# A change to a kernel

A Trainium2 kernel in raw Bass. Each change is traced through the code before it is run; then its result is given, and at the end why.

## The inputs

From the reference program:

~~~python
kernel_name = 'mk_decoder_postln_d1_seqx_r4_e58c83'
~~~

The reference program's inputs, by name, type and shape:

~~~text
x: float32 [4, 512, 512]
ctx_2048: float32 [4, 1601, 512]
mask_BxS2_bk0: bool [4, 1601]
L0_attn_Wq: float32 [512, 512]
L0_attn_Wk: float32 [512, 512]
L0_attn_Wv: float32 [512, 512]
L0_attn_Wo: float32 [512, 512]
L0_ffn_gate_w: float32 [16, 512]
L0_ffn_expert_bias: float32 [16]
L0_ffn_w_gate: float32 [16, 256, 512]
L0_ffn_w_up: float32 [16, 256, 512]
L0_ffn_w_down: float32 [16, 512, 256]
L0_ffn_sw_gate: float32 [256, 512]
L0_ffn_sw_up: float32 [256, 512]
L0_ffn_sw_down: float32 [512, 256]
~~~

## The kernel

This version passes the check below. Parts that the changes do not touch are left out, as marked.

~~~python
from contextlib import ExitStack
import numpy as np
import concourse.bass as bass
from concourse import mybir
F32 = mybir.dt.float32
F32R = mybir.dt.float32r
BF16 = mybir.dt.bfloat16
U8 = mybir.dt.uint8
U32 = mybir.dt.uint32
ALU = mybir.AluOpType
ACT = mybir.ActivationFunctionType
AX = mybir.AxisListType.X
P = 128
B, T, D = 4, 512, 512
NH, HD = 16, 32
M = 1601
E, I, TOPK = 16, 256, 4
EPS = 1e-5
MASKED = -1e30
TT = T // P
NT = B * TT
DC = D // P
IC = I // P
HG = NH * HD // P
GH = NH // HG
QK = 2 * GH * HD
GW = QK + GH * HD
MQ = 402
# ... lines 29 to 32 left out
WE = 2 * DC * I + IC * D
PASSES = ((0, 0), (0, 1), (1, 0))
def self_attention(nc, sem, rows, xT, x, wqkvT, woT, rope):
    with ExitStack() as ctx:
        def sb(name, shape, dt=F32):
            return ctx.enter_context(nc.sbuf_tensor(name, shape, dt))
        x_raw = sb("x_raw", [P, DC, T])
        x_sp = sb("x_sp", [P, 2, DC, T], F32R)
        wqkv = sb("wqkv", [P, 2, DC, HG * GW], F32R)
        wo = sb("wo", [P, 2, HG, D], F32R)
        cos_t = sb("cos_t", [P, TT, GW - QK])
        sin_t = sb("sin_t", [P, TT, GW - QK])
        qk_cos = sb("qk_cos", [P, 2, TT, GH * HD])
        qk_sin = sb("qk_sin", [P, 2, TT, GH * HD])
        qk_sp = sb("qk_sp", [P, 2, TT, GH, 3, HD], F32R)
        v = sb("v", [P, 2, TT, GH * HD])
        q_st = sb("q_st", [P, GH, T], F32R)
        k_st = sb("k_st", [P, GH, T], F32R)
        p_t = sb("p_t", [P, GH, TT * (TT + 1) // 2 * P])
        row_max = sb("row_max", [P, TT, GH])
        neg_max = sb("neg_max", [P, TT, GH, 32], F32R)
        o_f = sb("o_f", [P, T])
        o_sp = sb("o_sp", [P, 2, HG, T], F32R)
        ident_f = sb("ident_f", [P, P])
        ident_r = sb("ident_r", [P, P], F32R)
        ident_b = sb("ident_b", [P, P], BF16)
        mask_qk = sb("mask_qk", [P, P], BF16)
        mask_kq = sb("mask_kq", [P, P], BF16)
        ones = sb("ones", [P, HD])
        proj_ps = ctx.enter_context(nc.psum_tensor("proj_ps", [P, 4, 512], F32))
        score_ps = ctx.enter_context(nc.psum_tensor("score_ps", [P, 2, 512], F32))
# ... lines 64 to 75 stand in the diff
        max_stacked_a, max_stacked_v = sem("max_stacked_a"), sem("max_stacked_v")
        scored_t, exped, summed = sem("scored_t"), sem("exped"), sem("summed")
        den_inv, o_scaled, o_hi, o_lo = sem("den_inv"), sem("o_scaled"), sem("o_hi"), sem("o_lo")
        out_proj, res_added = sem("out_proj"), sem("res_added")
        NG = B * HG
# ... lines 81 to 87 stand in the diff
                    body(0, hg, hg == 0, False)
                with eng.Fori(1, B - 1) as b:
                    for hg in range(HG):
                        body(b, hg, False, False)
                for hg in range(HG):
                    body(B - 1, hg, False, hg == HG - 1)
                finish()
            return run
# ... lines 96 to 112 stand in the diff
                    sp.dma_start(x_raw[:, :, :], xT[b]).then_inc(x_in, 16)
            @block.gpsimd
            def _(pool):
                nc.gpsimd.memset(ident_f[:, :], 1.0).then_inc(const_pool, 1)
                nc.gpsimd.memset(ident_b[:, :], 1.0).then_inc(const_pool, 1)
                nc.gpsimd.memset(mask_qk[:, :], 0.0).then_inc(const_pool, 1)
# ... lines 119 to 123 left out
                                            base=0, pattern=[[-1, P]], channel_multiplier=1).then_inc(const_pool, 1)
                nc.gpsimd.affine_select(out=mask_qk[:, :], in_=mask_qk[:, :], compare_op=ALU.is_ge, fill=MASKED,
                                        base=0, pattern=[[-1, P]], channel_multiplier=1).then_inc(const_pool, 1)
                nc.gpsimd.affine_select(out=mask_kq[:, :], in_=mask_kq[:, :], compare_op=ALU.is_ge, fill=MASKED,
                                        base=0, pattern=[[1, P]], channel_multiplier=-1).then_inc(const_pool, 1)
                def lo_x(b):
# ... lines 130 to 142 stand in the diff
                                            ALU.subtract).then_inc(o_lo, 1)
                def group(b, hg, first, last):
                    g = b * HG + hg
# ... lines 146 to 166 stand in the diff
                    nc.scalar.activation(x_sp[:, 0, :, :], x_raw[:, :, :], ACT.Copy).then_inc(x_hi, 1)
                def keep_v(g, par):
                    act.wait_ge(projected, g * TT + TT)
# ... lines 170 to 184 stand in the diff
                        act.wait_ge(out_proj, g)
                    nc.scalar.activation(o_sp[:, 0, hg, :], o_f[:, :], ACT.Copy).then_inc(o_hi, 1)
                def group(b, hg, first, last):
                    g = b * HG + hg
                    act.wait_ge(scored_t, g * GH * TT)
                    for h in range(GH):
                        act.wait_ge(turned, g * 2 * GH + 2 * h + 1)
                        nc.scalar.activation(q_st[0:3 * HD, h, :], proj_ps[0:3 * HD, 2 * h % 4, :],
                                             ACT.Copy).then_inc(q_stacked, 1)
                    if not first:
                        hi_out(g - 1, (hg - 1) % HG)
                    act.wait_ge(max_turned, g + 1)
                    for h in range(0, GH, 2):
                        nc.scalar.activation(q_st[3 * HD:P, h, :], den_ps[32 * h:32 * h + 32, :],
                                             ACT.Copy).then_inc(max_stacked_a, 1)
                    act.wait_ge(summed, g)
                    for kc in range(TT):
                        w = T - kc * P
                        for h in range(GH):
                            n = kc * GH + h
                            act.wait_ge(scored_t, g * GH * TT + n + 1)
# ... lines 206 to 220 stand in the diff
                dve.wait_ge(const_pool, 9)
                nc.vector.tensor_copy(ident_r[:, :], ident_f[:, :]).then_inc(const_ready, 1)
                nc.vector.memset(neg_max[:, :, :, :].bitcast(F32), 0.0).then_inc(const_ready, 1)
# ... lines 224 to 240 stand in the diff
                                                ALU.mult).then_inc(roped, 1)
                        swapped = proj_ps[:, :, part].rearrange("p t (n two) -> p t n two", two=2)[:, :, :, ::-1]
# ... lines 243 to 262 stand in the diff
                    for h in range(GH):
# ... lines 264 to 273 stand in the diff
                            dve.wait_ge(scored, g * GH * TT + n + 1)
                            if n == 0:
# ... lines 276 to 281 stand in the diff
                                            ALU.mult).then_inc(max_hi, 1)
                    dve.wait_ge(max_hi, g + 1)
# ... lines 284 to 289 stand in the diff
                                              ).then_inc(max_stacked_v, 1)
# ... lines 291 to 296 stand in the diff
                rotate(0)
                dve.wait_ge(rows_in, 16)
                groups(group, finish)(dve)
            @block.tensor
            def _(pe):
                products = [(tt, c, n) for tt in range(TT) for c in range(DC) for n in range(3)]
                def project(g, hg, start, stop):
                    for tt, c, n in products[start:stop]:
                        xs, ws = PASSES[n]
                        mm = nc.tensor.matmul(proj_ps[:, tt, 0:GW], x_sp[:, xs, c, tt * P:(tt + 1) * P],
                                              wqkv[:, ws, c, hg * GW:(hg + 1) * GW],
                                              start=(c == 0 and n == 0), stop=(c == DC - 1 and n == 2))
                        if c == DC - 1 and n == 2:
# ... lines 310 to 322 stand in the diff
                def scores(g, qt, half):
                    w = (qt + 1) * P
                    for h in range(2 * half, 2 * half + 2):
                        n = qt * GH + h
                        if qt == 0:
# ... lines 328 to 331 left out
                        else:
                            pe.wait_ge(exped, g * GH * TT)
                        wide = max(w, 2 * P)
                        nc.tensor.matmul(score_ps[:, n % 2, 0:wide], q_st[0:3 * HD, h, qt * P:w],
                                         k_st[0:3 * HD, h, 0:wide], start=True, stop=False)
                        nc.tensor.matmul(score_ps[:, n % 2, w - P:w], ident_b[:, :], mask_qk[:, :],
                                         start=False, stop=True).then_inc(scored, 1)
                def scores_t(g, kc, half):
                    q0 = min(kc * P, T - 2 * P)
                    for h in range(2 * half, 2 * half + 2):
                        n = kc * GH + h
                        if kc == 0 and h % 2 == 0:
                            pe.wait_ge(max_stacked_a, g * (GH // 2) + h // 2 + 1)
                        if kc == 0 and h % 2 == 1:
                            pe.wait_ge(max_stacked_v, g * (GH // 2) + h // 2 + 1)
                        if n >= 2:
                            pe.wait_ge(exped, g * GH * TT + n - 1)
                        nc.tensor.matmul(score_ps[:, n % 2, q0:T], k_st[:, h, kc * P:(kc + 1) * P],
                                         q_st[:, h, q0:T], start=True, stop=False)
                        nc.tensor.matmul(score_ps[:, n % 2, kc * P:(kc + 1) * P], ident_b[:, :],
                                         mask_kq[:, :], start=False, stop=True).then_inc(scored_t, 1)
                def values(g, hg, kc):
                    pe.wait_ge(exped, g * GH * TT + (kc + 1) * GH)
                    for h in range(GH):
                        nc.tensor.matmul(o_ps[h * HD:(h + 1) * HD, kc * P:T], v[:, hg % 2, kc, h * HD:(h + 1) * HD],
                                         p_t[:, h, p_at[kc]:p_at[kc] + T - kc * P],
                                         start=(kc == 0), stop=(kc == TT - 1))
                def weight_sums(g, kc):
                    for h in range(GH):
                        mm = nc.tensor.matmul(den_ps[h * HD:(h + 1) * HD, kc * P:T], ones[:, :],
                                              p_t[:, h, p_at[kc]:p_at[kc] + T - kc * P],
                                              start=(kc == 0), stop=(kc == TT - 1))
# ... lines 364 to 373 stand in the diff
                            mm = nc.tensor.transpose(proj_ps[0:3 * HD, n % 4, tt * P:(tt + 1) * P].bitcast(F32R),
# ... lines 375 to 383 stand in the diff
                    for n in range(2 * TT):
                        scores(g, n // 2, n % 2)
                        if n == 1 and not last:
                            pe.wait_ge(q_stacked, g * GH + GH)
# ... lines 388 to 400 stand in the diff
                    scores_t(g, 0, 0)
                    if not last:
                        project(g + 1, (hg + 1) % HG, at + 7, len(products))
                    scores_t(g, 0, 1)
                    for kc in range(1, TT):
                        scores_t(g, kc, 0)
                        values(g, hg, kc - 1)
                        scores_t(g, kc, 1)
                        weight_sums(g, kc - 1)
                    values(g, hg, TT - 1)
                    weight_sums(g, TT - 1).then_inc(summed, 1)
                pe.wait_ge(const_ready, 3)
                pe.wait_ge(w_lo, W_LOADS)
                pe.wait_ge(x_lo, 1)
                project(0, 0, 0, len(products))
                groups(group, lambda: project_out(B - 1))(pe)
def layer_norm(nc, sem, ctx, rows, name):
# ... lines 418 to 432 left out
    def root(act, b):
        mine = slice(b * TT, b * TT + TT)
        act.wait_ge(eps_set, 1)
        act.wait_ge(aggregated, b * TT + TT)
        nc.scalar.activation(rstd[:, mine], mean_var[:, mine, 1], ACT.Sqrt, bias=eps[:, 0:1]).then_inc(rooted, 1)
    def normalise(dve, b):
        mine = slice(b * TT, b * TT + TT)
        dve.wait_ge(aggregated, b * TT + TT)
        nc.vector.tensor_scalar(half_v[:, mine], mean_var[:, mine, 1], EPS, -0.5, ALU.add, ALU.mult
                                ).then_inc(inverted, 1)
        dve.wait_ge(rooted, b + 1)
        nc.vector.reciprocal(rstd[:, mine], rstd[:, mine]).then_inc(inverted, 1)
        for n in range(2):
            dve.wait_ge(inverted, b * 5 + 2 + n)
            nc.vector.tensor_tensor(half_v[:, mine], half_v[:, mine], rstd[:, mine], ALU.mult).then_inc(inverted, 1)
        dve.wait_ge(inverted, b * 5 + 4)
        nc.vector.scalar_tensor_tensor(rstd[:, mine], half_v[:, mine], 1.5, rstd[:, mine], ALU.add, ALU.mult
                                       ).then_inc(inverted, 1)
        dve.wait_ge(inverted, b * 5 + 5)
        for t in range(b * TT, b * TT + TT):
            nc.vector.tensor_scalar(rows[:, t, :], rows[:, t, :], mean_var[:, t, 0:1], rstd[:, t:t + 1],
                                    ALU.subtract, ALU.mult).then_inc(normed, 1)
    return statistics, root, normalise, normed
def cross_attention(nc, sem, rows, ctxT, ctx_rows, mask):
    with ExitStack() as ctx:
        def sb(name, shape, dt=F32):
            return ctx.enter_context(nc.sbuf_tensor(name, shape, dt))
        statistics, root, normalise, normed = layer_norm(nc, sem, ctx, rows, "norm1")
        raw = sb("raw", [P, 2, 4 * D])
        ct = sb("ct", [P, 2, DC, MP], F32R)
        cr = sb("cr", [P, 2, MC, D], F32R)
        x1 = sb("x1", [P, TT, D])
# ... lines 465 to 475 left out
        score_ps = ctx.enter_context(nc.psum_tensor("c_score_ps", [P, 4, 512], F32))
        turn_ps = ctx.enter_context(nc.psum_tensor("c_turn_ps", [P, 2, 512], F32))
        out_ps = ctx.enter_context(nc.psum_tensor("c_out_ps", [P, 2, 512], F32))
# ... lines 479 to 484 left out
        scored, maxed, exped = sem("c_scored"), sem("c_maxed"), sem("c_exped")
        inverted, w_turned, w_hi, w_lo = sem("c_inverted"), sem("c_w_turned"), sem("c_w_hi"), sem("c_w_lo")
        read_out, written = sem("c_read_out"), sem("c_written")
        SCALE = float(D) ** -0.5
        row_groups = [(c, min(c + 4, MC - 1)) for c in range(0, MC - 1, 4)] + [(MC - 1, MC)]
        LOADS = DC + len(row_groups)
        TG = [(c, min(c + 4, MC)) for c in range(0, MC, 4)]
        NG = len(TG)
        TURNS = {MC - 8: 0, MC - 6: 1, MC - 4: 2, MC - 2: 3}
        assert LOADS % 2 == 0 and TT % 2 == 0 and len(TURNS) == DC
        def places(n):
# ... lines 496 to 499 left out
            return (raw[0:k, n % 2, 0:(c1 - c0) * D],
                    *(cr[0:k, part, c0:c1, :].rearrange("p c d -> p (c d)") for part in range(2)))
        def loaded(b, n):
            return b * (16 * LOADS // 2) + 16 * (n // 2 + 1)
        with nc.Block() as block:
            @block.sync
            def _(sp):
                def load(b, n):
                    dst = places(n)[0]
                    if n < DC:
                        sp.dma_start(dst, ctxT[b, :, n, :]).then_inc(raw_in[n % 2], 16)
                    elif n < LOADS - 1:
                        c0, c1 = row_groups[n - DC]
                        sp.dma_start(dst.rearrange("p (c d) -> p c d", d=D),
                                     ctx_rows[b, c0 * P:c1 * P, :].rearrange("(c p) d -> p c d", p=P)
                                     ).then_inc(raw_in[n % 2], 16)
                    else:
                        sp.dma_start(dst, ctx_rows[b, (MC - 1) * P:M, :]).then_inc(raw_in[n % 2], 16)
                def rest(b):
                    for n in range(2, LOADS):
                        sp.wait_ge(raw_lo, b * LOADS + n - 1)
# ... lines 521 to 523 left out
                sp.wait_ge(consts, 5)
                sp.dma_start(mask_u8[:, 0:M], mask[0]).then_inc(mask_in, 16)
                rest(0)
                with sp.Fori(1, B) as b:
                    sp.wait_ge(mask_read, b * 2)
                    sp.wait_ge(raw_lo, b * LOADS - 1)
                    load(b, 0)
                    sp.dma_start(mask_u8[:, 0:M], mask[b]).then_inc(mask_in, 16)
                    sp.wait_ge(raw_lo, b * LOADS)
                    load(b, 1)
                    rest(b)
            @block.gpsimd
            def _(pool):
# ... lines 537 to 543 left out
            @block.scalar
            def _(act):
                def hi_context(b, n):
                    act.wait_ge(raw_in[n % 2], loaded(b, n))
                    src, hi, _ = places(n)
                    nc.scalar.activation(hi, src, ACT.Copy).then_inc(raw_hi, 1)
                def hi_x1(b, c):
                    act.wait_ge(x1_turned, b * DC + c + 1)
                    nc.scalar.activation(x1_t[:, 0, c, :], turn_ps[:, c % 2, :], ACT.Copy).then_inc(x1_hi, 1)
                def batch(b, last):
                    for qt in range(TT):
                        n = b * TT + qt
                        act.wait_ge(maxed, n * 2 + 2)
                        act.wait_ge(w_turned, n * NG)
                        nc.scalar.activation(weigh[:, :].rearrange("p (f m) -> p f m", f=4), score_ps[:, :, 0:MQ],
                                             ACT.Exp, bias=stat[:, qt % 2, 1:2], scale=SCALE,
                                             accum_out=stat[:, qt % 2, 2:3]).then_inc(exped, 1)
# ... lines 561 to 564 left out
                        if qt == TT - 1 and not last:
# ... lines 566 to 570 left out
                        for i, (c0, c1) in enumerate(TG):
                            act.wait_ge(w_turned, n * NG + i + 1)
                            k = P if c1 < MC else ML
                            nc.scalar.activation(weigh_t[0:k, 0, c0:c1, :].rearrange("p c q -> p (c q)"),
                                                 turn_ps[0:k, i % 2, 0:(c1 - c0) * P], ACT.Copy).then_inc(w_hi, 1)
                        if qt == 1 and not last:
                            act.wait_ge(normed, (b + 1) * TT + TT)
                            act.wait_ge(x1_turned, (b + 1) * DC)
                            nc.scalar.activation(x1[:, :, :], rows[:, bass.ds((b + 1) * TT, TT), :], ACT.Copy
# ... lines 580 to 595 left out
            def _(dve):
                def lo_context(b, n):
                    src, hi, lo = places(n)
                    dve.wait_ge(raw_hi, b * LOADS + n + 1)
                    nc.vector.tensor_tensor(lo, src, hi.bitcast(F32), ALU.subtract).then_inc(raw_lo, 1)
                def lo_x1(b, c):
                    dve.wait_ge(x1_hi, b * DC + c + 1)
                    nc.vector.tensor_tensor(x1_t[:, 1, c, :], turn_ps[:, c % 2, :], x1_t[:, 0, c, :].bitcast(F32),
                                            ALU.subtract).then_inc(x1_lo, 1)
# ... lines 605 to 610 left out
                def maximum(b, qt):
                    n = b * TT + qt
                    dve.wait_ge(scored, n + 1)
                    if qt == 0:
                        nc.vector.tensor_copy(kept[:, :], score_ps[:, 0, MQ:MQ + 1]).then_inc(kept_done, 1)
# ... lines 616 to 620 left out
                def write(b, qt):
# ... lines 622 to 624 left out
                    row = rows[:, b * TT + qt, :]
                    nc.vector.scalar_tensor_tensor(row, out_ps[:, qt % 2, :], stat[:, qt % 2, 3:4], row,
                                                   ALU.mult, ALU.add).then_inc(written, 1)
                def batch(b, last):
                    for qt in range(TT):
                        n = b * TT + qt
                        dve.wait_ge(exped, n + 1)
# ... lines 632 to 634 left out
                        nc.vector.reciprocal(stat[:, qt % 2, 3:4], stat[:, qt % 2, 3:4]).then_inc(inverted, 1)
# ... lines 636 to 649 left out
                        for i, (c0, c1) in enumerate(TG):
                            dve.wait_ge(w_hi, n * NG + i + 1)
                            k = P if c1 < MC else ML
                            nc.vector.tensor_tensor(weigh_t[0:k, 1, c0:c1, :].rearrange("p c q -> p (c q)"),
                                                    turn_ps[0:k, i % 2, 0:(c1 - c0) * P],
                                                    weigh_t[0:k, 0, c0:c1, :].rearrange("p c q -> p (c q)").bitcast(F32),
                                                    ALU.subtract).then_inc(w_lo, 1)
# ... lines 657 to 665 left out
                for part in range(2):
                    nc.vector.memset(ct[:, part, :, M:MP].bitcast(F32), 0.0).then_inc(zeroed, 1)
                    nc.vector.memset(cr[:, part, MC - 1, :].bitcast(F32), 0.0).then_inc(zeroed, 1)
# ... lines 669 to 684 left out
            def _(pe):
                def turn_x1(b, c, src):
# ... lines 687 to 690 left out
                    else:
                        pe.wait_ge(w_lo, b * (TT * NG) - NG - 1 + c)
                    for t in range(TT):
                        mm = nc.tensor.transpose(turn_ps[:, c % 2, t * P:(t + 1) * P],
                                                 src[:, t, c * P:(c + 1) * P], ident[:, :])
                    mm.then_inc(x1_turned, 1)
                def scores(b, qt):
                    n = b * TT + qt
                    pe.wait_ge(exped, n)
# ... lines 700 to 709 left out
                    for c in range(DC):
                        if qt == 0:
                            pe.wait_ge(raw_lo, b * LOADS + c + 1)
                        for xs, cs in PASSES:
                            for f in range(4):
                                mm = nc.tensor.matmul(score_ps[:, f, 0:MQ], x1_t[:, xs, c, qt * P:(qt + 1) * P],
                                                      ct[:, cs, c, f * MQ:(f + 1) * MQ], start=False,
                                                      stop=(c == DC - 1 and (xs, cs) == PASSES[-1]))
                    mm.then_inc(scored, 1)
                def batch(b, last):
                    for qt in range(TT):
# ... lines 721 to 725 left out
                        pe.wait_ge(exped, n + 1)
                        if qt == TT - 1 and not last:
                            pe.wait_ge(x1_lo, (b + 1) * DC + DC)
                        for i, (c0, c1) in enumerate(TG):
                            if i >= 2:
                                pe.wait_ge(w_lo, n * NG + i - 1)
                            for c in range(c0, c1):
                                k = P if c < MC - 1 else ML
                                mm = nc.tensor.transpose(turn_ps[0:k, i % 2, (c - c0) * P:(c - c0 + 1) * P],
                                                         weigh[:, c * P:c * P + k], ident[:, :])
                            mm.then_inc(w_turned, 1)
                        if qt >= 1:
                            pe.wait_ge(written, n - 1 if qt > 1 else b * TT)
                        for c in range(MC):
# ... lines 740 to 745 left out
                            pe.wait_ge(w_lo, n * NG + c // 4 + 1)
                            if qt == 0:
                                pe.wait_ge(raw_lo, b * LOADS + min(DC + c // 4, LOADS - 1) + 1)
                            for m, (ws, cs) in enumerate(PASSES):
                                mm = nc.tensor.matmul(out_ps[:, qt % 2, :], weigh_t[0:k, ws, c, :],
                                                      cr[0:k, cs, c, :], start=(c == 0 and m == 0),
                                                      stop=(c == MC - 1 and m == 2))
                        mm.then_inc(read_out, 1)
# ... lines 754 to 761 left out
def experts(nc, sem, rows, w_experts, gate_wT, expert_bias, out):
    with ExitStack() as ctx:
        def sb(name, shape, dt=F32):
            return ctx.enter_context(nc.sbuf_tensor(name, shape, dt))
# ... lines 766 to 769 left out
        w_raw = sb("w_raw", [P, WE])
# ... lines 771 to 789 left out
        up_ps = ctx.enter_context(nc.psum_tensor("up_ps", [P, IC, T], F32))
        down_ps = ctx.enter_context(nc.psum_tensor("down_ps", [P, TT, D], F32))
        turn_ps, logit_ps, score_ps = down_ps, up_ps[:, 0, :], up_ps[:, 1, :]
        gate_in, consts = sem("r_gate_in"), sem("r_consts")
        gw_hi, gw_lo = sem("r_gw_hi"), sem("r_gw_lo")
        turned, x2_hi, x2_lo = sem("r_turned"), sem("r_x2_hi"), sem("r_x2_lo")
        logits, logits_out, scores_turned = sem("r_logits"), sem("r_logits_out"), sem("r_scores_turned")
        scored, step = sem("r_scored"), sem("r_step")
        w_in, w_hi, w_lo = sem("m_w_in"), sem("m_w_hi"), sem("m_w_lo")
# ... lines 799 to 803 left out
        PART = WE // SPLITS
        ROUTE_STEPS = 1 + 2 * NT + 1 + TOPK + 5
        def gate_w(par, part, c, i):
            at = c * I + i * P
            return w_sp[:, par, part, at:at + P]
        def up_w(par, part, c, i):
            at = DC * I + c * I + i * P
            return w_sp[:, par, part, at:at + P]
        def down_w(par, part, i):
            at = 2 * DC * I + i * D
# ... lines 814 to 831 left out
        with nc.Block() as block:
            @block.sync
            def _(sp):
                sp.dma_start(w_raw[:, :], w_experts[0]).then_inc(w_in, 16)
                sp.wait_ge(consts, 4)
                sp.dma_start(gw[:, :, 0:E], gate_wT).then_inc(gate_in, 16)
                sp.dma_start(bias[:, :], expert_bias).then_inc(gate_in, 16)
                with sp.Fori(1, ALL) as e:
                    sp.wait_ge(w_lo, e * SPLITS)
                    sp.dma_start(w_raw[:, :], w_experts[e]).then_inc(w_in, 16)
                for b in range(B):
                    sp.wait_ge(out_normed, (b + 1) * TT)
                    sp.dma_start(out[b].rearrange("(t p) d -> p t d", p=P), rows[:, b * TT:(b + 1) * TT, :]
                                 ).then_inc(stored, 16)
                sp.wait_ge(stored, B * 16)
            @block.gpsimd
            def _(pool):
# ... lines 849 to 856 left out
            def _(act):
                def split(e, par, n):
                    act.wait_ge(w_in, e * 16 + 16)
                    nc.scalar.activation(w_sp[:, par, 0, n * PART:(n + 1) * PART], w_raw[:, n * PART:(n + 1) * PART],
                                         ACT.Copy).then_inc(w_hi, 1)
# ... lines 862 to 898 left out
            def _(dve):
                def split(e, par, n):
                    part = slice(n * PART, (n + 1) * PART)
# ... lines 902 to 990 left out
            def _(pe):
                def front(e, par, blk):
# ... lines 993 to 995 left out
                    for ps, w, free, done in ((gate_ps, gate_w, silu_done, gate_done), (up_ps, up_w, h_done, up_done)):
# ... lines 997 to 999 left out
                        for i in range(IC):
                            for c in range(DC):
                                for n, (ws, xs) in enumerate(PASSES):
                                    mm = nc.tensor.matmul(ps[:, i, :], w(par, ws, c, i),
# ... lines 1004 to 1006 left out
                def back(e, par, blk):
                    u = e * B + blk
                    pe.wait_ge(h_lo, u + 1)
                    for tt in range(TT):
                        if not isinstance(u, int) or u >= 1:
                            pe.wait_ge(combined, (u - 1) * TT + tt + 1)
                        for i in range(IC):
                            for n, (hs, ws) in enumerate(PASSES):
                                mm = nc.tensor.matmul(down_ps[:, tt, :], h_sp[:, blk % 2, hs, i, tt * P:(tt + 1) * P],
# ... lines 1016 to 1020 left out
                for b in range(B):
                    pe.wait_ge(x2_normed, b * TT + TT)
                    for c in range(DC):
                        if b >= 1:
                            pe.wait_ge(x2_lo, (b - 1) * DC + c + 1)
                        for t in range(TT):
                            mm = nc.tensor.transpose(turn_ps[:, c, t * P:(t + 1) * P],
# ... lines 1028 to 1031 left out
                    for c in range(DC):
                        pe.wait_ge(x2_lo, b * DC + c + 1)
                        for n, (ws, xs) in enumerate(PASSES):
                            mm = nc.tensor.matmul(logit_ps, gw_sp[:, ws, c, :], x2_t[:, xs, c, b * T:(b + 1) * T],
# ... lines 1036 to 1040 left out
                    for t in range(TT):
                        mm = nc.tensor.transpose(score_ps[:, t * P:(t + 1) * P], logits_t[:, t * P:(t + 1) * P],
# ... lines 1043 to 1045 left out
def decoder_block(nc, xT, x, ctxT, ctx_rows, mask, wqkvT, woT, rope, w_experts, gate_wT, expert_bias, out):
    with ExitStack() as ctx:
        def sem(name):
            return ctx.enter_context(nc.semaphore(name))
        rows = ctx.enter_context(nc.sbuf_tensor("rows", [P, NT, D], F32))
# ... lines 1051 to 1093 left out
~~~

## The check

Each version is built for the chip and then run in the instruction-level simulator with its race detector on. The run must end, and the outputs must be finite and agree with the reference within bounds. A version can fail by a data race, a semaphore race, a deadlock, NaN or inf, wrong values, a read of memory that it has not written, or a refusal by the build. The simulator fills memory that was never written with NaN and refuses most reads of bytes that still belong to an earlier tile. The race detector takes semaphore waits and drains, with what follows from them, as order. Queue order serves between TensorE's matmuls and transposes, except in the row-tile case below; on another engine it does not order a compute instruction's write after an earlier compute instruction's read, whatever the distance. It also counts as data races, when nothing orders them, two engines on one PSUM bank and 32-partition quadrant, reads included; two matmuls from different row tiles of one tiling mode into one bank and quadrant; and two Pool instructions in which different Q7 cores both read or both write the same 16 partitions, the cores being counted from each operand's start partition. A wait on an engine's compute instruction covers its earlier compute instructions. Most reads of SBUF or PSUM bytes last written under another tensor's name are refused, padding included.

## Change 1, to the kernel above

~~~diff
--- before.py
+++ after.py
@@ -64,12 +64,13 @@
         o_ps = ctx.enter_context(nc.psum_tensor("o_ps", [P, 512], F32))
         den_ps = ctx.enter_context(nc.psum_tensor("den_ps", [P, 512], F32))
         tables_in, x_in, rows_in = sem("tables_in"), sem("x_in"), sem("rows_in")
-        w_in = sem("w_in")
+        w_in = [sem(f"w_in{slot}") for slot in range(3)]
         const_pool, const_ready = sem("const_pool"), sem("const_ready")
         w_hi, w_lo = sem("w_hi"), sem("w_lo")
         x_hi, x_lo = sem("x_hi"), sem("x_lo")
         projected, roped = sem("projected"), sem("roped")
-        v_copied, qk_hi, qk_lo = sem("v_copied"), sem("qk_hi"), sem("qk_lo")
+        v_copied = sem("v_copied")
+        q_hi, q_lo, k_hi, k_lo = sem("q_hi"), sem("q_lo"), sem("k_hi"), sem("k_lo")
         turned, q_stacked, k_stacked = sem("turned"), sem("q_stacked"), sem("k_stacked")
         scored, maxed, max_hi, max_lo = sem("scored"), sem("maxed"), sem("max_hi"), sem("max_lo")
         max_turned = sem("max_turned")
@@ -81,7 +82,20 @@
         assert HG == TT
         p_at = [sum(TT - j for j in range(kc)) * P for kc in range(TT)]
         W_LOADS = DC + 1
-        w_view = x_raw[:, :, :].rearrange("p c t -> p (c t)")
+        w_raw = p_t[:, :, :].rearrange("p h n -> p (h n)")
+        def weight_load(n):
+            slot = n % 3
+            if n < DC:
+                return slot, w_raw[:, slot * HG * GW:(slot + 1) * HG * GW], wqkv[:, 0, n, :], wqkv[:, 1, n, :]
+            assert (slot, n) == (1, DC) and HG * GW + HG * D <= 3 * HG * GW
+            return slot, w_raw[:, HG * GW:HG * GW + HG * D], *(wo[:, part, :, :].rearrange("p g n -> p (g n)")
+                                                               for part in range(2))
+        def split_places(s):
+            stack = qk_sp[:, s, :, :, :, :].rearrange("p t h n d -> p (t h) n d")
+            src = qk_cos[:, s, :, :].rearrange("p t (h d) -> p (t h) d", d=HD)
+            return src, (stack[:, :, 0:2, :], stack[:, :, 0:3:2, :])[s], stack[:, :, 0, :], stack[:, :, 2 - s, :]
+        def twice(src):
+            return src.unsqueeze(2).broadcast_to([P, TT * GH, 2, HD])
         def groups(body, finish):
             def run(eng):
                 for hg in range(HG):
@@ -96,17 +110,17 @@
         with nc.Block() as block:
             @block.sync
             def _(sp):
-                sp.dma_start(cos_t[:, :, :], rope[0]).then_inc(tables_in, 16)
-                sp.dma_start(sin_t[:, :, :], rope[1]).then_inc(tables_in, 16)
+                sp.dma_start(x_raw[:, :, :], xT[0]).then_inc(x_in, 16)
                 for n in range(W_LOADS):
-                    if n >= 1:
-                        sp.wait_ge(w_lo, n)
-                    if n < DC:
-                        sp.dma_start(w_view[:, 0:HG * GW], wqkvT[:, n, :]).then_inc(w_in, 16)
-                    else:
-                        sp.dma_start(w_view[:, 0:HG * D], woT).then_inc(w_in, 16)
-                sp.wait_ge(w_lo, W_LOADS)
-                sp.dma_start(x_raw[:, :, :], xT[0]).then_inc(x_in, 16)
+                    if n == DC:
+                        sp.wait_ge(w_lo, 3)
+                    elif n >= 3:
+                        sp.wait_ge(w_lo, n - 2)
+                    slot, place, _, _ = weight_load(n)
+                    sp.dma_start(place, wqkvT[:, n, :] if n < DC else woT).then_inc(w_in[slot], 16)
+                    if n == 2:
+                        sp.dma_start(cos_t[:, :, :], rope[0]).then_inc(tables_in, 16)
+                        sp.dma_start(sin_t[:, :, :], rope[1]).then_inc(tables_in, 16)
                 sp.dma_start(rows[:, :, :], x).then_inc(rows_in, 16)
                 with sp.Fori(1, B) as b:
                     sp.wait_ge(x_lo, b)
@@ -130,13 +144,10 @@
                     pool.wait_ge(x_hi, b + 1)
                     nc.gpsimd.tensor_tensor(x_sp[:, 1, :, :], x_raw[:, :, :], x_sp[:, 0, :, :].bitcast(F32),
                                             ALU.subtract).then_inc(x_lo, 1)
-                def lo_qk(g):
-                    for s in range(2):
-                        pool.wait_ge(qk_hi, g * 2 + s + 1)
-                        block = qk_sp[:, s, :, :, :, :].rearrange("p t h n d -> p (t h) n d")
-                        nc.gpsimd.tensor_tensor(block[:, :, 2 - s, :],
-                                                qk_cos[:, s, :, :].rearrange("p t (h d) -> p (t h) d", d=HD),
-                                                block[:, :, 0, :].bitcast(F32), ALU.subtract).then_inc(qk_lo, 1)
+                def lo_q(g):
+                    pool.wait_ge(q_hi, g + 1)
+                    src, _, hi, lo = split_places(0)
+                    nc.gpsimd.tensor_tensor(lo, src, hi.bitcast(F32), ALU.subtract).then_inc(q_lo, 1)
                 def lo_out(g, hg):
                     pool.wait_ge(o_hi, g + 1)
                     nc.gpsimd.tensor_tensor(o_sp[:, 1, hg, :], o_f[:, :], o_sp[:, 0, hg, :].bitcast(F32),
@@ -146,21 +157,14 @@
                     if not first:
                         lo_out(g - 1, (hg - 1) % HG)
                     if not last:
-                        lo_qk(g + 1)
+                        lo_q(g + 1)
                     if hg == HG - 2 and not (isinstance(b, int) and b == B - 1):
                         lo_x(b + 1)
                 lo_x(0)
-                lo_qk(0)
+                lo_q(0)
                 groups(group, lambda: lo_out(NG - 1, HG - 1))(pool)
             @block.scalar
             def _(act):
-                for n in range(W_LOADS):
-                    act.wait_ge(w_in, 16 * (n + 1))
-                    if n < DC:
-                        nc.scalar.activation(wqkv[:, 0, n, :], w_view[:, 0:HG * GW], ACT.Copy).then_inc(w_hi, 1)
-                    else:
-                        nc.scalar.activation(wo[:, 0, :, :].rearrange("p g n -> p (g n)"), w_view[:, 0:HG * D],
-                                             ACT.Copy).then_inc(w_hi, 1)
                 def split_x(b):
                     act.wait_ge(x_in, b * 16 + 16)
                     act.wait_ge(projected, b * (HG * TT))
@@ -170,15 +174,11 @@
                     if not isinstance(g, int) or g >= 2:
                         act.wait_ge(summed, g - 1)
                     nc.scalar.activation(v[:, par, :, :], proj_ps[:, :, QK:GW], ACT.Copy).then_inc(v_copied, 1)
-                def hi_qk(g):
-                    act.wait_ge(roped, g * 5 + 5)
+                def hi_q(g):
+                    act.wait_ge(roped, g * 6 + 3)
                     act.wait_ge(turned, g * 2 * GH)
-                    for s in range(2):
-                        blocks = slice(0, 2) if s == 0 else slice(0, 3, 2)
-                        nc.scalar.activation(qk_sp[:, s, :, :, blocks, :].rearrange("p t h two d -> p (t h) two d"),
-                                             qk_cos[:, s, :, :].rearrange("p t (h d) -> p (t h) d", d=HD)
-                                             .unsqueeze(2).broadcast_to([P, TT * GH, 2, HD]),
-                                             ACT.Copy).then_inc(qk_hi, 1)
+                    src, two_hi, _, _ = split_places(0)
+                    nc.scalar.activation(two_hi, twice(src), ACT.Copy).then_inc(q_hi, 1)
                 def hi_out(g, hg):
                     act.wait_ge(o_scaled, g + 1)
                     if hg == 0:
@@ -206,15 +206,20 @@
                             nc.scalar.activation(p_t[:, h, p_at[kc]:p_at[kc] + w],
                                                  score_ps[:, n % 2, kc * P:T], ACT.Exp,
                                                  scale=float(HD) ** -0.5).then_inc(exped, 1)
-                        if kc == 0 and not last:
-                            keep_v(g + 1, (hg + 1) % 2)
-                        if kc == 2 and not last:
-                            hi_qk(g + 1)
+                            if n == 1 and not last:
+                                keep_v(g + 1, (hg + 1) % 2)
+                    if not last:
+                        hi_q(g + 1)
                     if hg == HG - 2 and not (isinstance(b, int) and b == B - 1):
                         split_x(b + 1)
                 split_x(0)
+                for n in range(W_LOADS):
+                    slot, place, hi, _ = weight_load(n)
+                    act.wait_ge(w_in[slot], 16 * (n // 3 + 1))
+                    nc.scalar.activation(hi, place, ACT.Copy).then_inc(w_hi, 1)
                 keep_v(0, 0)
-                hi_qk(0)
+                hi_q(0)
+                act.wait_ge(w_lo, W_LOADS)
                 groups(group, lambda: hi_out(NG - 1, HG - 1))(act)
             @block.vector
             def _(dve):
@@ -224,17 +229,12 @@
                 nc.vector.memset(k_st[3 * HD:P, :, :].bitcast(F32), 1.0).then_inc(const_ready, 1)
                 for n in range(W_LOADS):
                     dve.wait_ge(w_hi, n + 1)
-                    if n < DC:
-                        nc.vector.tensor_tensor(wqkv[:, 1, n, :], w_view[:, 0:HG * GW],
-                                                wqkv[:, 0, n, :].bitcast(F32), ALU.subtract).then_inc(w_lo, 1)
-                    else:
-                        nc.vector.tensor_tensor(wo[:, 1, :, :].rearrange("p g n -> p (g n)"), w_view[:, 0:HG * D],
-                                                wo[:, 0, :, :].rearrange("p g n -> p (g n)").bitcast(F32),
-                                                ALU.subtract).then_inc(w_lo, 1)
+                    _, place, hi, lo = weight_load(n)
+                    nc.vector.tensor_tensor(lo, place, hi.bitcast(F32), ALU.subtract).then_inc(w_lo, 1)
                 def rotate(g):
                     dve.wait_ge(projected, g * TT + TT)
                     dve.wait_ge(v_copied, g + 1)
-                    dve.wait_ge(qk_lo, g * 2)
+                    dve.wait_ge(q_lo, g)
                     for s in range(2):
                         part = slice(s * QK // 2, (s + 1) * QK // 2)
                         nc.vector.tensor_tensor(qk_cos[:, s, :, :], proj_ps[:, :, part], cos_t[:, :, :],
@@ -243,20 +243,30 @@
                         nc.vector.tensor_tensor(qk_sin[:, s, :, :].rearrange("p t (n two) -> p t n two", two=2),
                                                 swapped, sin_t[:, :, :].rearrange("p t (n two) -> p t n two", two=2),
                                                 ALU.mult).then_inc(roped, 1)
-                    dve.wait_ge(roped, g * 5 + 4)
-                    nc.vector.tensor_tensor(qk_cos[:, :, :, :], qk_cos[:, :, :, :], qk_sin[:, :, :, :],
-                                            ALU.add).then_inc(roped, 1)
+                        dve.wait_ge(roped, g * 6 + 3 * s + 2)
+                        nc.vector.tensor_tensor(qk_cos[:, s, :, :], qk_cos[:, s, :, :], qk_sin[:, s, :, :],
+                                                ALU.add).then_inc(roped, 1)
+                    dve.wait_ge(roped, g * 6 + 6)
+                    dve.wait_ge(turned, g * 2 * GH)
+                    src, two_hi, hi, lo = split_places(1)
+                    nc.vector.tensor_copy(two_hi, twice(src)).then_inc(k_hi, 1)
+                    dve.wait_ge(k_hi, g + 1)
+                    nc.vector.tensor_tensor(lo, src, hi.bitcast(F32), ALU.subtract).then_inc(k_lo, 1)
+                def invert_sums(g, qt):
+                    if qt == 0:
+                        dve.wait_ge(summed, g + 1)
+                        dve.wait_ge(o_lo, g)
+                    mine = slice(qt * P, (qt + 1) * P)
+                    nc.vector.reciprocal(o_f[:, mine], den_ps[:, mine]).then_inc(den_inv, 1)
                 def finish_out(g):
-                    dve.wait_ge(summed, g + 1)
-                    dve.wait_ge(o_lo, g)
-                    nc.vector.reciprocal(o_f[:, :], den_ps[:, :]).then_inc(den_inv, 1)
-                    dve.wait_ge(den_inv, g + 1)
+                    dve.wait_ge(den_inv, g * TT + TT)
                     nc.vector.tensor_tensor(o_f[:, :], o_ps[:, :], o_f[:, :], ALU.mult).then_inc(o_scaled, 1)
                 def add_residual(b):
                     for tt in range(TT):
                         dve.wait_ge(out_proj, b * TT + tt + 1)
                         row = rows[:, b * TT + tt, :]
-                        nc.vector.tensor_tensor(row, score_ps[:, tt % 2, :], row, ALU.add).then_inc(res_added, 1)
+                        nc.vector.tensor_tensor(row, (o_ps, den_ps)[tt % 2][:, :], row, ALU.add
+                                                ).then_inc(res_added, 1)
                 def group(b, hg, first, last):
                     g = b * HG + hg
                     dve.wait_ge(scored_t, g * GH * TT)
@@ -264,10 +274,6 @@
                         dve.wait_ge(turned, g * 2 * GH + 2 * h + 2)
                         nc.vector.tensor_copy(k_st[0:3 * HD, h, :], proj_ps[0:3 * HD, (2 * h + 1) % 4, :]
                                               ).then_inc(k_stacked, 1)
-                    if not first:
-                        finish_out(g - 1)
-                        if hg == 0:
-                            add_residual(b - 1)
                     for qt in range(TT):
                         for h in range(GH):
                             n = qt * GH + h
@@ -276,6 +282,11 @@
                                 dve.wait_ge(max_lo, g)
                             nc.vector.tensor_reduce(row_max[:, qt, h:h + 1], score_ps[:, n % 2, 0:(qt + 1) * P],
                                                     AX, ALU.max).then_inc(maxed, 1)
+                            if n % 2 == 1 and not first:
+                                if 1 <= n // 2 <= TT:
+                                    invert_sums(g - 1, n // 2 - 1)
+                                elif n // 2 == TT + 1:
+                                    finish_out(g - 1)
                     dve.wait_ge(maxed, g * GH * TT + GH * TT)
                     dve.wait_ge(max_turned, g)
                     nc.vector.tensor_scalar(neg_max[:, :, :, 0], row_max[:, :, :], -1.0, None,
@@ -284,6 +295,8 @@
                     nc.vector.scalar_tensor_tensor(neg_max[:, :, :, 1], row_max[:, :, :], -1.0,
                                                    neg_max[:, :, :, 0].bitcast(F32), ALU.mult, ALU.subtract
                                                    ).then_inc(max_lo, 1)
+                    if hg == 0 and not first:
+                        add_residual(b - 1)
                     dve.wait_ge(max_turned, g + 1)
                     for h in range(1, GH, 2):
                         nc.vector.tensor_copy(q_st[3 * HD:P, h, :], den_ps[32 * h:32 * h + 32, :]
@@ -291,6 +304,8 @@
                     if not last:
                         rotate(g + 1)
                 def finish():
+                    for qt in range(TT):
+                        invert_sums(NG - 1, qt)
                     finish_out(NG - 1)
                     add_residual(B - 1)
                 dve.wait_ge(tables_in, 32)
@@ -310,13 +325,12 @@
                             mm.then_inc(projected, 1)
                 def project_out(b):
                     pe.wait_ge(o_lo, b * HG + HG)
-                    pe.wait_ge(exped, (b + 1) * (HG * GH * TT))
                     for tt in range(TT):
                         if tt >= 2:
                             pe.wait_ge(res_added, b * TT + tt - 1)
                         for c in range(HG):
                             for n, (os, ws) in enumerate(PASSES):
-                                mm = nc.tensor.matmul(score_ps[:, tt % 2, :], o_sp[:, os, c, tt * P:(tt + 1) * P],
+                                mm = nc.tensor.matmul((o_ps, den_ps)[tt % 2][:, :], o_sp[:, os, c, tt * P:(tt + 1) * P],
                                                       wo[:, ws, c, :], start=(c == 0 and n == 0),
                                                       stop=(c == HG - 1 and n == 2))
                         mm.then_inc(out_proj, 1)
@@ -364,10 +378,13 @@
                     return mm
                 def group(b, hg, first, last):
                     g = b * HG + hg
-                    pe.wait_ge(qk_lo, g * 2 + 2)
+                    pe.wait_ge(q_lo, g + 1)
+                    pe.wait_ge(roped, g * 6 + 5)
                     pe.wait_ge(v_copied, g + 1)
                     for n in range(2 * GH):
                         h, s = n // 2, n % 2
+                        if n == 1:
+                            pe.wait_ge(k_lo, g + 1)
                         if n >= 4:
                             pe.wait_ge(k_stacked if s else q_stacked, g * GH + h - 1)
                         for tt in range(TT):
@@ -375,9 +392,6 @@
                                                      qk_sp[:, s, tt, h, :, :].rearrange("p n d -> p (n d)"),
                                                      ident_r[:, :])
                         mm.then_inc(turned, 1)
-                    if hg == 0 and not first:
-                        project_out(b - 1)
-                        pe.wait_ge(res_added, b * TT)
                     if hg == HG - 1 and not last:
                         pe.wait_ge(x_lo, b + 2)
                     STEP = 5
@@ -388,13 +402,17 @@
                             pe.wait_ge(k_stacked, g * GH + GH)
                         if n >= 1 and not last:
                             project(g + 1, (hg + 1) % HG, (n - 1) * STEP, n * STEP)
+                    if hg == 0 and not first:
+                        project_out(b - 1)
+                    at = (2 * TT - 1) * STEP
                     pe.wait_ge(max_lo, g + 1)
+                    if hg == 0 and not first:
+                        pe.wait_ge(res_added, b * TT)
                     pe.wait_ge(o_scaled, g)
                     for qt in range(TT):
                         mm = nc.tensor.transpose(den_ps[:, qt * P:(qt + 1) * P].bitcast(F32R),
                                                  neg_max[:, qt, :, :].rearrange("p h n -> p (h n)"), ident_r[:, :])
                     mm.then_inc(max_turned, 1)
-                    at = (2 * TT - 1) * STEP
                     if not last:
                         project(g + 1, (hg + 1) % HG, at, at + 7)
                     pe.wait_ge(maxed, g * GH * TT + GH * TT)
~~~

### Trace

1. Hunks, in order.
   - Semaphores: `w_in` becomes three, and `qk_hi/qk_lo` become `q_hi, q_lo, k_hi, k_lo`.
   - Weight staging moves from `x_raw` to `p_t` (`weight_load`). Helpers `split_places` and `twice` are added.
   - sync: `x_raw` is loaded first, then weights in slots, with the tables after n == 2.
   - Pool: `lo_q` handles the q half only.
   - ACT: weight splits follow `split_x(0)`. `hi_q` replaces `hi_qk`, `keep_v` moves to n == 1, and a wait on `w_lo` is added.
   - DVE: `rotate` gives six `roped` per group and splits k itself. `invert_sums` works per 128 columns, and the finish of the last group is spread into the max loop. `add_residual` follows `max_lo` and reads `o_ps`/`den_ps`.
   - PE: `project_out` writes `o_ps`/`den_ps` after the scores. Waits move to `q_lo`, `roped`, `k_lo`.

2. Staging sizes. HG = 4, GH = 4, QK = 256, GW = 384, so HG*GW = 1536 and HG*D = 2048. `p_t` has 4*10*128 = 5120 floats. Slots are 0:1536, 1536:3072 and 3072:4608. Load 4 covers 1536:3584, that is slot 1 and part of slot 2. Is anything there still being read? `if n == DC: sp.wait_ge(w_lo, 3)` means loads 0, 1 and 2 are split. Load 3 goes to slot 0 after `w_lo >= 1`. Each `w_lo` follows a DVE wait on `w_hi`, so ACT's read is covered too.

3. Staging semaphores. Loads 0 and 3 use `w_in[0]` with waits 16 and 32; loads 1 and 4 use `w_in[1]` with 16 and 32; load 2 uses `w_in[2]` with 16. The second DMA on a semaphore is issued only after a `w_lo` that itself follows the first wait. The Trainium skill warns that two DMAs in flight on one semaphore can fill each other's count; that cannot occur here. The two table DMAs share one semaphore, but `dve.wait_ge(tables_in, 32)` needs both in full.

4. Can an exp overwrite `p_t` while DVE still reads weights? ACT runs `act.wait_ge(w_lo, W_LOADS)` before the groups, and all five loads were waited on by ACT itself. At startup ACT waits on `x_in`, then the weights, then `projected`; PE waits on `w_lo` and `x_lo`; DVE needs only `const_pool` and `w_hi`. No cycle.

5. `roped` counts for group g. Multiplies for q give 1 and 2, and the wait is g*6+2. The add gives 3. k gives 4 and 5, with wait g*6+5, and its add gives 6. `hi_q` waits g*6+3, so the q sum is complete. PE waits g*6+5, so all four readers of `proj_ps` for rope are done, and `v_copied` covers ACT's read. Hence transpose n = 0 into bank 0 is safe, and n = 1 additionally waits on `k_lo`.

6. Write-after-read on the rope buffers. `rotate(g+1)` writes `qk_cos[:,0]` after `q_lo >= g+1`, which follows Pool and ACT reads. `qk_cos[:,1]` was read by DVE's own k split, and queue order does not serve there. DVE's group g waits `turned >= g*8+2`, and PE gave that only after `pe.wait_ge(k_lo, g + 1)`. The later rotate is therefore ordered. `qk_sin` was read by the adds, covered by `dve.wait_ge(roped, g * 6 + 6)`.

7. `qk_sp`. For s = 1 the highs go to positions 0 and 2 and the low to 1; for s = 0 highs go to 0 and 1 and the low to 2, as `2 - s` gives. That is the removed code's layout. DVE's `tensor_copy` takes an SBUF broadcast source of [P,16,2,32] and an equal output, written as F32R as `ident_r` already is. The low subtraction waits `k_hi`. Old PE reads are covered by `turned >= g*8` in both `hi_q` and `rotate`; Pool inherits it through `q_hi`.

8. DVE max loop, g ≥ 1. Odd n = 3, 5, 7, 9 run `invert_sums(g-1, 0..3)`, and n = 11 runs `finish_out(g-1)`. The first inversion waits `summed >= g` and `o_lo >= g-1`, so `o_f` is free of ACT and Pool reads of group g-2. `den_inv` grows by four per group and `finish_out` waits (g-1)*4+4. In `finish` the same four calls come first, so the last count agrees.

9. Deadlock? ACT group g stacks all of q before `hi_out`, which waits `o_scaled >= g`, met at n = 11. PE's scores to n = 11 need stacked q and k and `maxed`, not ACT's later work. Pool's `lo_out` then gives `o_lo`. PE's `project_out(b-1)` comes after all 16 scores, so its `o_lo >= b*4` can be met.

10. Next link: `project_out` at tt = 2 needs `res_added >= (b-1)*4+1`. DVE reaches `add_residual(b-1)` after `max_lo`, which needs only scores already issued and the previous `max_turned`. PE then passes `max_lo`, waits `res_added >= b*4` and transposes into `den_ps`; DVE waits `max_turned` only after adding. ACT's `out_proj` wait in `hi_out` for hg == 0 comes one group later. No cycle.

11. Are `o_ps` and `den_ps` free for `project_out`? `o_lo >= b*4` follows `o_scaled`, which follows the DVE reads of both. ACT's and DVE's reads of the turned maxima preceded the exps and `summed`. tt = 2 and 3 reuse the banks after the matching addition. The transposes into `den_ps` and the later `values` into `o_ps` follow `res_added`. For hg ≠ 0 `pe.wait_ge(o_scaled, g)` closes the inversion reads.

12. Removed waits. The `exped` wait in `project_out` guarded `score_ps`, which it no longer writes. The early `res_added` wait before scores guarded the same banks. Scores' printed `pe.wait_ge(exped, g * GH * TT)` still guards against the exps. The lines 328 to 331 are not shown, and no change touches them.

13. `keep_v` at n == 1: ACT waits `projected`. PE finishes the projection between `scores_t(g,0,0)` and `scores_t(g,0,1)`, needing only exps not yet due. DVE issues its `max_stacked_v` before `rotate`, so exp 1 can run. `v[par]` waits `summed >= g`, past the values of g-1. `hi_q` at the end of ACT's group waits only `rotate`. Pool's `lo_q(g+1)` then precedes `lo_x(b+1)`, and `split_x` follows `hi_q`: same order on both.

14. Forecast. No fault was found. The riskiest new access is `project_out` into `o_ps` and `den_ps` between their softmax uses; `pe.wait_ge(o_lo, b * HG + HG)` opens it and `pe.wait_ge(res_added, b * TT)` closes it. The second is DVE's rewrite of `qk_cos[:,1]`, closed by the `turned` wait. The version should pass.

Verdict before the run: it passes the check (chance of passing: 90 in 100).

### Result

The version passed the check.

## Why change 1 passed

A near version failed with a data race:

~~~text
PsumBankConflict: PSUM bank conflict (core 0): PE WRITE(proj_ps) and the earlier DVE READ(proj_ps) both use PSUM bank 0, partitions 0-31, and nothing orders them: the earlier instruction is DVE instruction #13 and engine PE is only synchronized with DVE instructions through #11.
Prior Instruction I-1096 : DVE TensorTensor out=[dt.float32@qk_sin_set+512:[[1024, 128], [1, 512]]] in=[dt.float32@proj_ps_set+129:[[2048, 128], [512, 4], [2, 64], [-1, 2]], dt.float32@sin_t_set:[[512, 128], [1, 512]]] op=AluOpType.mult  update:S[roped]++1
[cut]
~~~

From that version to this one:

~~~diff
--- before.py
+++ after.py
@@ -380,4 +380,5 @@
                     g = b * HG + hg
                     pe.wait_ge(q_lo, g + 1)
+                    pe.wait_ge(roped, g * 6 + 5)
                     pe.wait_ge(v_copied, g + 1)
                     for n in range(2 * GH):
~~~

The tightest place is the first transpose of a group. At `n` = 0 PE writes `proj_ps` bank 0, while DVE's rope multiplies read all four banks of `proj_ps`.

`lo_q` follows `hi_q`, whose wait on `roped` goes only to `g * 6 + 3`, the q sum. So `pe.wait_ge(q_lo, g + 1)` says nothing about the two k multiplies, counts 4 and 5. `k_lo` does cover them, but its wait comes only at `n == 1`, after the first write.

The near version lacked `pe.wait_ge(roped, g * 6 + 5)`. Its message pairs the PE write with the DVE read at `proj_ps_set+129`, writing `qk_sin_set+512`: the k-half sine multiply. It says PE is synchronized only through DVE #11. Counting two constant instructions, the `k_st` memset and five weight splits as 1 to 8, `rotate(0)` puts the q sum at #11 and this multiply at #13, which agrees.

The added wait reaches count 5, and a wait on an engine's compute instruction covers its earlier compute instructions. `v_copied` covers ACT's read. The deciding rule is the check's: two engines on one bank and 32-partition quadrant, reads included. The PSUM page of the Trainium skill describes the same collision on the chip; this pair on a chip is not run.

The trace in hindsight. The forecast was right. Step 5 decided it: it counted the k multiplies as 4 and 5 and closed `n` = 0 with `g*6+5`, the line the near version lacked. Step 14 ranked other accesses as riskier.

Step 4, "DVE needs only `const_pool` and `w_hi`", is false: start-up also waits `tables_in` 32, `projected` and `v_copied` in `rotate(0)`, and `rows_in` 16. Step 13, "`hi_q` at the end of ACT's group waits only `rotate`", is false: `hi_q(g+1)` waits `roped` at (g+1)*6+3 and `turned` at (g+1)*8. Its phrase "needing only exps not yet due" is wrong too: `project` has no wait on `exped`, and `scores_t(g, 0, 0)` has none because its `n` is below 2, so the projection needs no exp of its group. Step 10's "needs only scores already issued and the previous `max_turned`" leaves out the max loop's waits on `summed`, `o_lo` and `den_inv`. None of these closes a cycle.

Step 12 touches left-out lines and says so. The pass settles, for the simulator, the deadlock questions and the reuse of `o_ps` and `den_ps`.

To carry over. When a combined completion wait is split into halves, list every reader of the shared PSUM banks and check that the first write waits on the readers of both halves, not only on the half whose data it consumes.
